# A change to a kernel

A Trainium2 kernel in raw Bass. Each change is traced through the code before it is run; then its result is given, and at the end why.

## The inputs

The reference program's inputs, by name, type and shape:

~~~text
x: float32 [6250, 128]
src: int32 [106250]
dst: int32 [106250]
edge_attr_128: float32 [106250, 128]
L0_gnn_phm_rule: float32 [4, 4, 4]
L0_gnn_W: float32 [4, 32, 32]
L0_gnn_bias: float32 [128]
L0_gnn_beta: float32 []
L1_gnn_W: float32 [128, 128]
L1_gnn_a: float32 [64]
~~~

## The kernel

This version passes the check below. Parts that the changes do not touch are left out, as marked.

~~~python
import concourse.bass as bass
from concourse import mybir
from contextlib import ExitStack
F32 = mybir.dt.float32
BF16 = mybir.dt.bfloat16
I32 = mybir.dt.int32
# ... lines 7 to 13 stand in the diff
                stage(s - lag, (s - lag) % unroll, (s - lag) // unroll)
    turns = (count - 1) // unroll
    first = -(-(max(lag for lag, _ in stages) + reach) // unroll)
    for s in range(first * unroll):
        static_step(s)
    with eng.Fori(first, turns) as i:
# ... lines 20 to 26 stand in the diff
        for lag, stage in stages:
            if 0 <= s - lag < count:
                stage(s - lag)
def apart(eng):
    eng.nop(nofuse=True)
def later(item, n):
    return not isinstance(item, int) or item >= n
def gnn_kernel(nc, x_in, src_in, dst_in, ea_in, rule_in, w0_in, bias_in, beta_in, w1_in, a_in, out):
    N, D = x_in.shape
    E = src_in.shape[0]
    PH = rule_in.shape[0]
    DB = D // PH
    HD = a_in.shape[0] // 2
    H = D // HD
    GB = 4
    GE = GB * P
    RING = 8
    NG = -(-E // (GE * RING)) * RING
# ... lines 45 to 47 left out
    NT = -(-N // P)
    LAST = N - (NT - 1) * P
    NBAT = -(-NT // GB)
    TW = D + 2 * H
    IN_BANK = 3
# ... lines 53 to 55 left out
    WIN = GE
# ... lines 57 to 60 left out
    WGT = 4
    HRING = 4
    assert NT % GB == 1 and (NBAT - 1) % WXB == 0 and WGT == WXB and NG % RING == 0
    ctx = ExitStack()
    with ctx:
        def sb(name, shape, dt=F32):
            return ctx.enter_context(nc.sbuf_tensor(name, shape, dt))
        def sem(name):
            return ctx.enter_context(nc.semaphore(name))
        def sems(name, n):
            return [sem(f"{name}{i}") for i in range(n)]
# ... lines 72 to 75 left out
        ident = sb("ident", [P, P])
# ... lines 77 to 82 left out
        head_pick = sb("head_pick", [P, H])
# ... lines 84 to 104 left out
        nodes = sb("nodes", [P, NT, D])
        hn = sb("hn", [P, 2, GB, D])
        hn_row = hn[:, :, :, :].rearrange("p u t d -> p u (t d)")
        hT = sb("hT", [P, 2, GE])
        stats = sb("stats", [P, NT, 6])
        mean_2 = sb("mean_2", [P, NT])
        spread_v = sb("spread_v", [P, NT])
        newton = sb("newton", [P, NT])
        norm = sb("norm", [P, 2, NT])
# ... lines 114 to 121 stand in the diff
        def over(buffer):
            flat = buffer[:, :, :] if len(buffer.shape) == 3 else buffer[:, :, :, :].rearrange("p a b c -> p a (b c)")
            return flat.rearrange("p a b -> p (a b)")[:, 0:CT * P].rearrange("p (t e) -> p t e", e=P)
        acc = sb("acc", [P, 2, N + WIN])
        msg = sb("msg", [P, RING, GB, TW])
        meta_g = sb("meta_g", [P, RING, 2 * GB], I32)
        flags = sb("flags", [P, 2, HALF * GE + 1], BF16)
        window = sb("window", [P, RING, GB, H])
# ... lines 130 to 132 left out
        drop = sb("drop", [P, RING])
        scale = sb("scale", [P, RING])
        carried = sb("carried", [P, 2])
        wgt = sb("wgt", [P, WGT, GB, D])
        prod = sb("prod", [P, 2, GB, D])
        onehot = sb("onehot", [P, RING, GB, P])
# ... lines 139 to 144 stand in the diff
        dst_i, prev_i, src_i = (over(b).bitcast(I32) for b in (pos, elu_e, fin))
        dst_f, src_f, start_f = (over(b) for b in (aggT, hT, seg_max))
        sums = ctx.enter_context(nc.psum_tensor("sums", [P, 2, 2, WIN], F32))
        row_psum = sums[:, 1, 0, :]
# ... lines 149 to 155 stand in the diff
        self_pool = sem("self_pool")
        pads_in = sem("pads_in")
        edges_in = sem("edges_in")
        weights_in = sem("weights_in")
        x_loaded = sems("x_loaded", LDX)
# ... lines 161 to 180 left out
        ln0_h = sems("ln0_h", WXB)
        ln0_part = sem("ln0_part")
        ln0_sum = sems("ln0_sum", WXB)
        h_stored = sems("h_stored", WXB)
# ... lines 185 to 190 left out
        mid_agg = sem("mid_agg")
        mid_out = sem("mid_out")
        mid_h = sem("mid_h")
        mid_hT_psum = sem("mid_hT_psum")
        mid_hT = sem("mid_hT")
        mid_wx_psum = sem("mid_wx_psum")
# ... lines 197 to 212 stand in the diff
                flagged=sems(f"flagged{k}_", 2),
                loaded=sems(f"loaded{k}_", (RING, 0)[k]),
                windowed=sems(f"windowed{k}_", (0, RING)[k]),
                gathered=sems(f"gathered{k}_", (HRING, RING)[k]),
# ... lines 217 to 224 left out
                weighed=sem(f"weighed{k}"),
                onehots=sem(f"onehots{k}"),
                onehotsT=sem(f"onehotsT{k}"),
                spread=sem(f"spread{k}"),
                targets=sem(f"targets{k}"),
                logits=sem(f"logits{k}"),
                multiplied=sem(f"multiplied{k}"),
                summed=sem(f"summed{k}"),
                merged=sem(f"merged{k}"),
                factored=sem(f"factored{k}"),
                acts=sem(f"acts{k}"),
            )
        L0, L1 = layer_sems(0), layer_sems(1)
        NE_DMA = 9
# ... lines 239 to 246 stand in the diff
            parts = (word % OFF, word // OFF % OFF, word // (OFF * OFF))
            return [0] + [nc.s_assert_within(eng.snap(x), 0, WIN - P, skip_runtime_bounds_check_because=
                                             "9 bits each, made by a min with WIN - P") for x in parts]
        @block.sync
        def _(sp):
# ... lines 252 to 254 left out
            for k in range(LDX - 1):
                sp.dma_start(nodes[:, k * step:(k + 1) * step, :],
# ... lines 257 to 259 left out
            sp.dma_start(nodes[0:LAST, NT - 1, :], x_in[(NT - 1) * P:N, :]).then_inc(x_loaded[LDX - 1], 16)
# ... lines 261 to 277 left out
            sp.dma_start(bias_all[:, :], bias_in.rearrange("(a d) -> a d", a=1).to_broadcast([P, D])).then_inc(weights_in, 16)
            sp.dma_start(beta[:, :], beta_in.rearrange("(a d) -> a d", a=1).to_broadcast([P, 1])).then_inc(weights_in, 16)
# ... lines 280 to 302 left out
            def store_h(b, u, use):
                sp.wait_ge(ln0_h[u], use + 1)
                if isinstance(b, int) and b == NBAT - 1:
                    sp.dma_start(h_dram[b * GE:N, :], wgt[0:LAST, u, 0, :]).then_inc(h_stored[u], 16)
                else:
                    sp.dma_start(h_dram[bass.ds(b * GE, GE), :].rearrange("(t p) d -> p t d", p=P),
                                 wgt[:, u, :, :]).then_inc(h_stored[u], 16)
            sweep(sp, NBAT, WXB, [(0, store_h)])
            def load_lists(g, s, use, k):
                half = slice(s, s + HALF)
                if later(g, RING):
                    sp.wait_ge(k["onehots"], g - (RING - HALF))
# ... lines 315 to 323 left out
                sp.dma_start(meta_g[:, half, :], meta[:, bass.ds(g, HALF), :]).then_inc(k["listed"][s // HALF], 16)
            def load_flags(g, s, k, rows):
                if later(g, RING):
                    sp.wait_ge(k["dropped"], g - (RING - HALF))
# ... lines 328 to 331 left out
            def load0(g, s, use):
                if s % HALF == 0:
                    load_lists(g, s, use, L0)
                if later(g, RING):
                    sp.wait_ge(L0["multiplied"], g - (RING - 1))
# ... lines 337 to 355 left out
            def store_wx(b, u, use):
                sp.wait_ge(mid_wx, b + 1)
                if isinstance(b, int) and b == NBAT - 1:
                    sp.dma_start(wx_dram[b * GE:N, :], msg[0:LAST, u, 0, :]).then_inc(wx_stored[u], 16)
# ... lines 360 to 362 left out
            sweep(sp, NBAT, WXB, [(0, store_wx)])
            sp.wait_ge(packed_ready, 1)
            def load1(g, s, use):
                if s % HALF == 0:
                    load_lists(g, s, use, L1)
                if isinstance(g, int) and g == 0:
                    for u in range(WXB):
                        sp.wait_ge(wx_stored[u], 16 * ((NBAT - 1 - u) // WXB + 1))
                if later(g, RING):
                    sp.wait_ge(L1["targets"], g - (RING - 1))
                first = sp.value_load(blk_row[0:1, 1, bass.ds(g * GB, 1)], min_val=0, max_val=N - 1)
                offset = offsets(sp, g)
                for b in range(GB):
                    sp.dma_start(window[:, s, b, :], wx_dram[bass.ds(first + offset[b], P), D + H:TW]).then_inc(L1["windowed"][s], 16)
            def flags1(g, s, use):
# ... lines 378 to 393 stand in the diff
            left = max(E - g * GE, 0)
            return (left >= P) + (left % P > 0)
        @block.gpsimd
        def _(pool):
# ... lines 398 to 400 left out
            pool.memset(ident[:, :], 0.0).then_inc(self_pool, 1)
# ... lines 402 to 404 left out
            pool.memset(head_pick[:, :], 0.0).then_inc(self_pool, 1)
            pool.wait_ge(self_pool, 5)
            pool.affine_select(out=ident[:, :], in_=ident[:, :], pattern=[[-1, P]], compare_op=ALU.not_equal,
# ... lines 408 to 416 left out
            pool.affine_select(out=head_spread[:, :], in_=head_spread[:, :], pattern=[[1, D]], compare_op=ALU.is_ge,
                               fill=0.0, base=0, channel_multiplier=-HD).then_inc(self_pool, 1)
            pool.wait_ge(self_pool, 10)
            pool.affine_select(out=head_mask[:, :], in_=head_mask[:, :], pattern=[[HD, H]], compare_op=ALU.is_ge,
                               fill=0.0, base=HD - 1, channel_multiplier=-1).then_inc(self_pool, 1)
            pool.affine_select(out=head_spread[:, :], in_=head_spread[:, :], pattern=[[-1, D]], compare_op=ALU.is_ge,
                               fill=0.0, base=HD - 1, channel_multiplier=HD).then_inc(self_pool, 1)
# ... lines 424 to 431 left out
            def batch_numbers(b, u, done):
                n = 1 if isinstance(b, int) and b == NBAT - 1 else GB
                apart(pool)
                pool.tensor_copy(norm_b[:, u, :, 0:n], norm[:, :, bass.ds(b * GB, n)]).then_inc(done, 1)
# ... lines 436 to 439 left out
            def residual(b, u, use):
                if u not in DVE_SLOTS:
                    pool.wait_ge(ln0_h[u], use + 1)
                    apart(pool)
                    last = isinstance(b, int) and b == NBAT - 1
                    t = GB if not last else 1
                    tiles = nodes[:, bass.ds(b * GB, t), :] if not last else nodes[:, b * GB:b * GB + 1, :]
                    pool.tensor_tensor(tiles, tiles, wgt[:, u, 0:t, :], ALU.add).then_inc(ln0_sum[u], 1)
# ... lines 448 to 451 left out
            def gather0(g, s, use):
                pool.wait_ge(L0["listed"][s // HALF], 16 * (use + 1))
                if later(g, HRING):
                    pool.wait_ge(L0["lifted"], g - (HRING - 1))
                apart(pool)
                for b in range(GB):
                    pool.indirect_dma_start(hg[:, s % HRING, b, :], None, h_dram,
                                            bass.IndirectOffsetOnAxis(ap=meta_g[:, s, b:b + 1], axis=0)
                                            ).then_inc(L0["gathered"][s % HRING], 16)
            sweep_edges(pool, [(0, gather0)])
            def polish0(b):
                w = LAST if b == NBAT - 1 else GE
# ... lines 464 to 466 left out
                pool.tensor_tensor(diff[:, b % 2, 0:w], acc[:, 1, b * GE:b * GE + w], ring_h[:, b % HRING, 0:w], ALU.mult
                                   ).then_inc(mid_near, 1)
            straight(NBAT, [(0, polish0)])
            def gather1(g, s, use):
                pool.wait_ge(L1["listed"][s // HALF], 16 * (use + 1))
                if later(g, RING):
                    pool.wait_ge(L1["multiplied"], g - (RING - 1))
                apart(pool)
                for b in range(GB):
                    pool.indirect_dma_start(msg[:, s, b, :], None, wx_dram,
                                            bass.IndirectOffsetOnAxis(ap=meta_g[:, s, b:b + 1], axis=0)
                                            ).then_inc(L1["gathered"][s], 16)
# ... lines 479 to 492 stand in the diff
                if u not in DVE_SLOTS:
                    act.wait_ge(ln0_numbers, b + 1)
# ... lines 495 to 497 left out
                    apart(act)
                    for t in range(1 if isinstance(b, int) and b == NBAT - 1 else GB):
                        ins = act.activation(wgt[:, u, t, :], nodes[:, bass.ds(b * GB + t, 1), :].rearrange("p a d -> p (a d)"),
                                             ACT.Relu, bias=norm_b[:, u, 1, t:t + 1], scale=norm_b[:, u, 0, t:t + 1])
                    ins.then_inc(ln0_h[u], 1)
            act.wait_ge(const_ready, 1)
            meta_t = meta[:, :, :].rearrange("p (t g) k -> p t g k", t=CT)
            for t in range(CT):
                act.wait_ge(table_T, 2 * t + 1)
                act.activation(meta_t[:, t, :, 0:GB], bank[2][:, 0:P].rearrange("p (g b) -> p g b", b=GB), ACT.Copy
                               ).then_inc(table_out, 1)
                act.wait_ge(table_T, 2 * t + 2)
# ... lines 510 to 524 stand in the diff
                apart(act)
                act.activation(carried[:, :], acc[:, :, bass.ds(node, 1)].rearrange("p k a -> p (k a)"), ACT.Copy,
# ... lines 527 to 537 stand in the diff
            for u in range(WXB):
                if u not in DVE_SLOTS:
                    act.wait_ge(ln0_sum[u], (NBAT - 1 - u) // WXB + 1)
            def weigh0(g, s, use):
                act.wait_ge(L0["unturned"], g + 1)
                if later(g, WGT):
                    act.wait_ge(L0["summed"], g - (WGT - 1))
                act.activation(wgt[:, s % WGT, :, :], bank[2][:, :].rearrange("p (b d) -> p b d", b=GB), ACT.Exp)
                if later(g, 1):
                    act.wait_ge(L0["multiplied"], g)
                act.activation(wgt_psum, bank[2][:, :], ACT.Exp).then_inc(L0["weighed"], 1)
                act.wait_ge(L0["dropped"], g + 1)
                act.activation(scale[:, s:s + 1], drop[:, s:s + 1], ACT.Exp).then_inc(L0["factored"], 1)
            def merge0(g, s, use):
                merge(g, s, use, L0, None)
            def lift0(g, s, use):
                turn = 2 * use + (s >= HRING)
                act.wait_ge(L0["gathered"][s % HRING], 64 * (turn + 1))
                if later(g, 1):
                    act.wait_ge(L0["added"], g)
                act.activation(row_psum, ring_h[:, s % HRING, :], ACT.Copy).then_inc(L0["lifted"], 1)
            sweep_edges(act, [(5, merge0), (0, lift0), (3, weigh0)])
            act.wait_ge(L0["merged"], NG)
            def seed0(b):
                w = LAST if b == NBAT - 1 else GE
                if b >= HRING:
                    act.wait_ge(mid_out, b - HRING + 1)
                near = ring_h[:, b % HRING, 0:w]
                act.activation(near, acc[:, 1, b * GE:b * GE + w], ACT.Ln).then_inc(mid_log, 1)
                act.wait_ge(mid_log, b + 1)
                act.activation(bank[b % HRING][:, 0:w], near, ACT.Exp, scale=-1.0)
                act.activation(near, near, ACT.Exp, scale=-1.0).then_inc(mid_seed, 1)
            straight(NBAT, [(0, seed0)])
            act.wait_ge(normed, 2)
            def h1(b):
                if b >= 2:
                    act.wait_ge(mid_hT_psum, b - 1)
                for t in range(1 if b == NBAT - 1 else GB):
                    n = b * GB + t
                    ins = act.activation(hn[:, b % 2, t, :], nodes[:, n, :], ACT.Relu,
                                         bias=norm[:, 1, n:n + 1], scale=norm[:, 0, n:n + 1])
                ins.then_inc(mid_h, 1)
            straight(NBAT, [(0, h1)])
            def weigh1(g, s, use):
# ... lines 582 to 584 left out
                act.activation(head_wgt, logit_d[:, s % 2, :], ACT.Exp).then_inc(L1["headed"], 1)
                if later(g, WGT):
                    act.wait_ge(L1["summed"], g - (WGT - 1))
                act.activation(wgt[:, s % WGT, :, :].rearrange("p b (h d) -> p (b h) d", h=H),
                               logit_d[:, s % 2, :].rearrange("p (k a) -> p k a", a=1).to_broadcast([P, GB * H, HD]),
                               ACT.Exp).then_inc(L1["weighed"], 1)
                act.activation(scale[:, s:s + 1], bank[3][:, 64 + s:65 + s], ACT.Exp).then_inc(L1["factored"], 1)
            def spread1(g, s, use):
                act.wait_ge(L1["onehotsT"], g + 1)
# ... lines 594 to 619 stand in the diff
            links = [0]
            def link(ins):
                links[0] += 1
                ins.then_inc(setup_dve, 1)
                dve.wait_ge(setup_dve, links[0])
            def statistics(b):
                apart(dve)
                for t in range(1 if isinstance(b, int) and b == NBAT - 1 else GB):
                    ins = dve.bn_stats(stats[:, bass.ds(b * GB + t, 1), :].rearrange("p a k -> p (a k)"),
                                       nodes[:, bass.ds(b * GB + t, 1), :].rearrange("p a d -> p (a d)"))
                ins.then_inc(measured, 1)
            def norm_all_nodes():
# ... lines 632 to 634 left out
                link(dve.tensor_tensor(v, stats[:, :, 2], stats[:, :, 5], ALU.add))
# ... lines 636 to 675 left out
            def h0(b, u, use):
                if u in DVE_SLOTS:
# ... lines 678 to 684 left out
                    for t in range(GB):
                        ins = dve.tensor_scalar(run_max[:, 0, t * D:(t + 1) * D],
                                                nodes[:, bass.ds(b * GB + t, 1), :].rearrange("p a d -> p (a d)"),
                                                norm_b[:, u, 0, t:t + 1], norm_b[:, u, 1, t:t + 1], ALU.mult, ALU.add)
                    ins.then_inc(ln0_part, 1)
                    dve.wait_ge(ln0_part, 3 * made + 1)
                    lnx = run_max[:, 0, :].rearrange("p (t d) -> p t d", d=D)
                    dve.tensor_scalar(wgt[:, u, :, :], lnx, 0.0, None, ALU.max).then_inc(ln0_h[u], 1)
                    tiles = nodes[:, bass.ds(b * GB, GB), :]
                    dve.scalar_tensor_tensor(tiles, lnx, 0.0, tiles, ALU.max, ALU.add).then_inc(ln0_part, 2)
# ... lines 695 to 709 left out
            dve.tensor_scalar(beta_ident[:, :], ident[:, :], beta[:, 0:1], None, ALU.mult).then_inc(beta_ready, 1)
            for j in range(2):
                ins = dve.tensor_scalar(a_heads[:, j * H:(j + 1) * H], head_mask[:, :], a_col[:, j:j + 1], None, ALU.mult)
            ins.then_inc(a_made, 1)
            dve.wait_ge(aug_psum, 1)
            dve.tensor_copy(w1_aug[:, 0:D], bank[0][:, 0:D])
            dve.tensor_copy(w1_aug[:, D:TW], bank[0][:, D:TW]).then_inc(aug_ready, 1)
            def one_hot(g, s, use, k):
                if later(g, RING):
                    dve.wait_ge(k["summed"], g - (RING - 1))
                dve.wait_ge(k["listed"][s // HALF], 16 * (use + 1))
                key = meta_g[:, s, GB:2 * GB].bitcast(F32)
                for b in range(GB):
                    ins = dve.tensor_scalar(onehot[:, s, b, :], iota_f[:, :], key[:, b:b + 1], None, ALU.is_equal)
                ins.then_inc(k["onehots"], 1)
            def segment_max(g, s, use, k, n, data):
                par = s % 2
                run = run_max[0:n, par, :] if k is L0 else head_run
                run_end = run_max[0:n, 1 - par, GE - 1:GE] if k is L0 else seg_max[0:n, 1 - par, GE - 1:GE]
                lo = s % HALF * GE
                flag = flags[0:n, s // HALF, lo:lo + GE + 1]
                dve.wait_ge(k["flagged"][s // HALF], 16 * (use + 1))
                if isinstance(g, int) and g == 0:
                    before = -BIG
                else:
                    dve.wait_ge(k["dropped"], g)
                    before = run_end
                dve.tensor_tensor_scan(run, flag[:, 0:GE], data, before, ALU.add, ALU.max
                                       ).then_inc(k["scanned"], 1)
                dve.wait_ge(k["scanned"], 2 * g + 1)
                dve.tensor_tensor_scan(seg_max[0:n, par, ::-1], flag[:, GE:0:-1], run[:, ::-1], -BIG,
                                       ALU.add, ALU.max).then_inc(k["scanned"], 1)
                dve.wait_ge(k["scanned"], 2 * g + 2)
                if not (isinstance(g, int) and g == 0):
                    if later(g, RING):
                        dve.wait_ge(k["factored"], g - (RING - 1))
                    dve.scalar_tensor_tensor(drop[0:n, s:s + 1], run_end, seg_max[0:n, par, 0:1],
                                             flag[:, 0:1], ALU.subtract, ALU.add).then_inc(k["dropped"], 1)
                else:
                    dve.memset(drop[0:n, s:s + 1], 0.0).then_inc(k["dropped"], 1)
# ... lines 750 to 758 left out
            def maxima0(g, s, use):
                par = s % 2
# ... lines 761 to 766 left out
            def products0(g, s, use):
                if later(g, 2):
                    dve.wait_ge(L0["summed"], g - 1)
                dve.wait_ge(L0["weighed"], g + 1)
                dve.tensor_tensor(prod[:, s % 2, :, :], wgt_psum.rearrange("p (b d) -> p b d", b=GB), msg[:, s, :, 0:D],
                                  ALU.mult).then_inc(L0["multiplied"], 1)
            def one_hot0(g, s, use):
                if later(g, RING):
                    dve.wait_ge(L0["summed"], g - (RING - 1))
# ... lines 776 to 778 left out
                dve.tensor_tensor(onehot[:, s, :, :], steps, key, ALU.is_equal).then_inc(L0["onehots"], 1)
# ... lines 780 to 783 left out
            def part_of_bias(ins):
                parts[0] += 1
                ins.then_inc(bias_step, 1)
# ... lines 787 to 797 left out
            dve.wait_ge(L0["merged"], NG)
            def divide0(b):
# ... lines 800 to 804 left out
                dve.scalar_tensor_tensor(ring_h[:, b % HRING, 0:w], near, -1.0, acc[:, 0, b * GE:b * GE + w],
                                         ALU.mult, ALU.mult).then_inc(mid_agg, 1)
            def finish0(b):
                last = b == NBAT - 1
# ... lines 809 to 811 left out
                tiles = nodes[0:rows, b * GB:b * GB + t, :]
# ... lines 813 to 822 left out
            def hT1(b, u, use):
# ... lines 824 to 827 left out
                dve.tensor_copy(hT[:, u % 2, 0:w], bank[u % 2][:, 0:w]).then_inc(mid_hT, 1)
            def wx1(b, u, use):
# ... lines 830 to 832 left out
                if not (isinstance(b, int) and b == NBAT - 1):
                    dve.tensor_copy(msg[:, u, IN_BANK, :], sums[:, u % 2, 1, 0:TW])
                t = 1 if isinstance(b, int) and b == NBAT - 1 else IN_BANK
                dve.tensor_copy(msg[:, u, 0:t, :], bank[2 + u % 2][:, 0:t * TW].rearrange("p (t d) -> p t d", d=TW)
                                ).then_inc(mid_wx, 1)
            sweep(dve, NBAT, WXB, [(1, hT1), (3, wx1)])
            def one_hot1(g, s, use):
                one_hot(g, s, use, L1)
            def logits1(g, s, use):
                dve.wait_ge(L1["gathered"][s], 64 * (use + 1))
                dve.wait_ge(L1["targets"], g + 1)
                if later(g, 1):
                    dve.wait_ge(L1["logits"], 2 * g)
                dve.tensor_tensor(logit_v[:, :].rearrange("p (b h) -> p b h", h=H),
                                  bank[2][:, 0:GB * H].rearrange("p (b h) -> p b h", h=H),
                                  msg[:, s, :, D:D + H], ALU.add).then_inc(L1["logits"], 1)
                dve.wait_ge(L1["logits"], 2 * g + 1)
                dve.scalar_tensor_tensor(logit[:, s % WGT, :], logit_v[:, :], 0.2, logit_v[:, :], ALU.mult, ALU.max
                                         ).then_inc(L1["logits"], 1)
            def maxima1(g, s, use):
                dve.wait_ge(L1["msgT"], g + 1)
                segment_max(g, s, use, L1, H, bank[1][0:H, :])
            def shift1(g, s, use):
                dve.wait_ge(L1["unturned"], g + 1)
                if later(g, 2):
                    dve.wait_ge(L1["weighed"], g - 1)
                dve.tensor_tensor(logit_d[:, s % 2, :], logit[:, s % WGT, :], bank[3][:, 0:GB * H], ALU.subtract
                                  ).then_inc(L1["shifted"], 1)
            def products1(g, s, use):
                if later(g, 2):
                    dve.wait_ge(L1["summed"], g - 1)
                dve.wait_ge(L1["headed"], g + 1)
                head = head_wgt.rearrange("p (b h a) -> p b h a", h=H, a=1).to_broadcast([P, GB, H, HD])
# ... lines 866 to 906 stand in the diff
            pe.wait_ge(dst_rows, 1)
            pe.matmul(bank[0][:, 0:CT], group_pick[:, :], dst_f[:, :, 0], start=True, stop=True).then_inc(base_found, 1)
            pe.wait_ge(src_rows, 1)
            pe.wait_ge(key_rows, 1)
            for t in range(CT):
                if t:
                    pe.wait_ge(table_out, 2 * t - 1)
                pe.transpose(bank[2][:, 0:P], src_f[:, t, :], ident[:, :]).then_inc(table_T, 1)
                if t:
                    pe.wait_ge(table_out, 2 * t)
                pe.transpose(bank[3][:, 0:P], dst_f[:, t, :], ident[:, :]).then_inc(table_T, 1)
            pe.wait_ge(weights_in, 16 * W_DMA)
            pe.wait_ge(a_made, 1)
            pe.transpose(bank[0][:, 0:D], w1[:, :], ident[:, :])
            pe.matmul(bank[0][:, D:TW], w1[:, :], a_heads[:, :], start=True, stop=True).then_inc(aug_psum, 1)
            pe.wait_ge(aug_ready, 1)
            pe.wait_ge(packed_ready, 1)
# ... lines 924 to 940 stand in the diff
                pe.wait_ge(L0["added"], g + 1)
                if later(g, 2):
                    pe.wait_ge(L0["shifted"], g - 1)
                for b in range(GB):
                    ins = pe.matmul(bank[s % 2][:, b * P:(b + 1) * P], msg[:, s, b, 0:D], beta_ident[:, :],
                                    start=True, stop=True)
                ins.then_inc(L0["msgT"], 1)
            def unturn0(g, s, use):
                pe.wait_ge(L0["shifted"], g + 1)
                if later(g, 1):
                    pe.wait_ge(L0["weighed"], g)
                for b in range(GB):
                    ins = pe.transpose(bank[2][:, b * P:(b + 1) * P], diff[:, s % 2, b * P:(b + 1) * P], ident[:, :])
                ins.then_inc(L0["unturned"], 1)
            def sums0(g, s, use):
                segment_sums(g, s, L0)
# ... lines 957 to 960 left out
            def layer_out(b):
                last = b == NBAT - 1
# ... lines 963 to 965 left out
                elif b == 0:
                    pe.wait_ge(L0["merged"], NG)
                pe.matmul(sums[0:rows, b % 2, 0, 0:t * D], ones_parts[:, 0:rows],
                          bias_parts[:, 0:t, :].rearrange("p t d -> p (t d)"), start=True, stop=False, skip_group_check=True)
                pe.wait_ge(mid_agg, b + 1)
                for i in range(t):
                    ins = pe.matmul(sums[0:rows, b % 2, 0, i * D:(i + 1) * D],
                                    ring_h[:, b % HRING, i * P:i * P + rows], phm[:, :, :].rearrange("p j b -> p (j b)"),
                                    start=False, stop=(i == t - 1), skip_group_check=True)
                ins.then_inc(mid_out, 1)
            straight(NBAT, [(0, layer_out)])
            def turn_h(b, u, use):
# ... lines 978 to 980 left out
                for t in range(1 if isinstance(b, int) and b == NBAT - 1 else GB):
                    ins = pe.transpose(bank[u][:, t * P:(t + 1) * P], hn[:, u, t, :], ident[:, :])
                ins.then_inc(mid_hT_psum, 1)
            def layer_in(b, u, use):
# ... lines 985 to 989 left out
                for t in range(1 if isinstance(b, int) and b == NBAT - 1 else GB):
                    where = sums[:, u, 1, 0:TW] if t == IN_BANK else bank[2 + u][:, t * TW:(t + 1) * TW]
                    ins = pe.matmul(where, hT[:, u, t * P:(t + 1) * P], w1_aug[:, :], start=True, stop=True)
                ins.then_inc(mid_wx_psum, 1)
            sweep(pe, NBAT, 2, [(1, turn_h), (2, layer_in)])
            pe.wait_ge(mid_wx, NBAT)
            def onehotT1(g, s, use):
                pe.wait_ge(L1["onehots"], g + 1)
                if later(g, 1):
                    pe.wait_ge(L1["spread"], g)
                for b in range(GB):
                    ins = pe.transpose(bank[0][:, b * P:(b + 1) * P], onehot[:, s, b, :], ident[:, :])
                ins.then_inc(L1["onehotsT"], 1)
            def targets1(g, s, use):
                pe.wait_ge(L1["spread"], g + 1)
                pe.wait_ge(L1["windowed"][s], 16 * GB * (use + 1))
                if later(g, 1):
                    pe.wait_ge(L1["logits"], 2 * g - 1)
                for b in range(GB):
                    ins = pe.matmul(bank[2][:, b * H:(b + 1) * H], onehotT[:, s % 2, b * P:(b + 1) * P], window[:, s, b, :],
                                    start=True, stop=True)
                ins.then_inc(L1["targets"], 1)
            def turn1(g, s, use):
                pe.wait_ge(L1["logits"], 2 * g + 2)
                if later(g, 1):
                    pe.wait_ge(L1["scanned"], 2 * g - 1)
                for b in range(GB):
                    ins = pe.transpose(bank[1][0:H, b * P:(b + 1) * P], logit[:, s % WGT, b * H:(b + 1) * H], ident[:, :])
                ins.then_inc(L1["msgT"], 1)
            def unturn1(g, s, use):
                pe.wait_ge(L1["dropped"], g + 1)
                if later(g, 1):
                    pe.wait_ge(L1["shifted"], g)
                if later(g, 1):
                    pe.wait_ge(L1["factored"], g)
                pe.matmul(bank[3][:, 64 + s:65 + s], head_spread[:, :], drop[0:H, s:s + 1], start=True, stop=True)
# ... lines 1026 to 1047 stand in the diff
    import numpy as _np
    import concourse.bacc as _bacc
    from concourse.bass_utils import run_bass_kernel_spmd as _run
# ... lines 1051 to 1063 left out
~~~

## The check

Each version is built for the chip and then run in the instruction-level simulator with its race detector on. The run must end, and the outputs must be finite and agree with the reference within bounds. A version can fail by a data race, a semaphore race, a deadlock, NaN or inf, wrong values, a read of memory that it has not written, or a refusal by the build. The simulator fills memory that was never written with NaN and refuses most reads of bytes that still belong to an earlier tile.

## Change 1, to the kernel above

~~~diff
--- before.py
+++ after.py
@@ -7,7 +7,7 @@
 ALU = mybir.AluOpType
 ACT = mybir.ActivationFunctionType
 P = 128
-def sweep(eng, count, unroll, stages, reach=2):
+def sweep(eng, count, unroll, stages, reach=2, until=None):
     def static_step(s):
         for lag, stage in stages:
             if 0 <= s - lag < count:
@@ -20,7 +20,7 @@
         for u in range(unroll):
             for lag, stage in stages:
                 stage(i * unroll + (u - lag), (u - lag) % unroll, i if u >= lag else i - 1)
-    for s in range(turns * unroll, count + max(lag for lag, _ in stages)):
+    for s in range(turns * unroll, until or count + max(lag for lag, _ in stages)):
         static_step(s)
 def straight(count, stages):
     for s in range(count + max(lag for lag, _ in stages)):
@@ -114,8 +114,9 @@
         norm_b = sb("norm_b", [P, WXB, 2, GB])
         ring_h = sb("ring_h", [P, HRING, GE])
         hg = ring_h[:, :, :].rearrange("p r (b d) -> p r b d", d=D)
-        inv_head = sb("inv_head", [P, GB * H])
+        inv_head = sb("inv_head", [P, 2, GB * H])
         aggT = ring_h[:, 2:4, :]
+        FIN = 4
         pos = sb("pos", [P, 2, GE])
         elu_e = sb("elu_e", [P, 2, GE])
         fin = sb("fin", [P, 2, GE])
@@ -139,6 +140,8 @@
         onehotT = sb("onehotT", [P, 2, GE])
         bias_hi, bias_mid, bias_lo = (hn[:, 0, i, :].bitcast(BF16)[:, 0:D] for i in range(3))
         bias_rest = hn[:, 1, 0, :]
+        res = onehot[:, 0:FIN, :, :].rearrange("p s b d -> p s (b d)")
+        above = wgt[:, :, :, :].rearrange("p s b d -> p s (b d)")
         logit_v = sb("logit_v", [P, GB * H])
         logit = sb("logit", [P, WGT, GB * H])
         logit_d = sb("logit_d", [P, 2, GB * H])
@@ -149,7 +152,9 @@
         wgt_psum = sums[:, 1, 1, :]
         head_wgt = sums[:, 1, 0, 0:GB * H]
         head_run = sums[0:H, 1, 1, :]
-        bank = [ctx.enter_context(nc.psum_tensor(f"bank{i}", [P, GE], F32)) for i in range(4)]
+        banks = ctx.enter_context(nc.psum_tensor("banks", [P, 4, GE], F32))
+        bank = [banks[:, i, :] for i in range(4)]
+        own_sums, spare_sums = sums[:, 0, :, :], banks[:, 0:3:2, :]
         iota_psum = bank[3][:, 0:P]
         LDX = 5
         const_ready = sem("const_ready")
@@ -197,16 +202,16 @@
         mid_wx = sem("mid_wx")
         wx_stored = sems("wx_stored", WXB)
         pads_stored = sem("pads_stored")
-        fin_num = sem("fin_num")
-        fin_den = sem("fin_den")
         fin_psum = sem("fin_psum")
         fin_inv = sem("fin_inv")
         fin_y = sem("fin_y")
         fin_neg = sem("fin_neg")
         fin_exp = sem("fin_exp")
         fin_pos = sem("fin_pos")
+        fin_above = sem("fin_above")
+        fin_sum = sem("fin_sum")
         fin_out = sem("fin_out")
-        out_stored = sems("out_stored", 2)
+        out_stored = sems("out_stored", 4)
         def layer_sems(k):
             return dict(
                 listed=sems(f"listed{k}_", 2),
@@ -239,8 +244,13 @@
         W_DMA = 3 + 2 * PH + H
         self_res = sem("self_res")
         packed_ready = sem("packed_ready")
-        def sweep_edges(eng, stages):
-            sweep(eng, NG, RING, stages, reach=RING)
+        def sweep_edges(eng, stages, until=None):
+            sweep(eng, NG, RING, stages, reach=RING, until=until)
+        def extent(b):
+            return (1, LAST) if b == NBAT - 1 else (GB, P)
+        def last(stage, back, **where):
+            g = NG - 1 - back
+            stage(g, g % RING, g // RING, **where)
         block = ctx.enter_context(nc.Block())
         def offsets(eng, g):
             word = eng.value_load(packed[0:1, bass.ds(g, 1)], min_val=0, max_val=(WIN - P) * (1 + OFF + OFF * OFF))
@@ -378,16 +388,17 @@
                 if s % HALF == 0:
                     load_flags(g, s, L1, H)
             sweep_edges(sp, [(0, load1), (2, flags1)])
-            def store_out(b, u, use):
+            def store_out(b):
+                t, r = extent(b)
                 sp.wait_ge(fin_out, b + 1)
-                if isinstance(b, int) and b == NBAT - 1:
-                    sp.dma_start(out[b * GE:N, :], fin[0:LAST, u, 0:D]).then_inc(out_stored[u], 16)
+                if t == 1:
+                    sp.dma_start(out[b * GE:N, :], res[0:r, b % FIN, 0:D]).then_inc(out_stored[b % FIN], 16)
                 else:
-                    sp.dma_start(out[bass.ds(b * GE, GE), :].rearrange("(t p) d -> p t d", p=P),
-                                 fin[:, u, :].rearrange("p (t d) -> p t d", d=D)).then_inc(out_stored[u], 16)
-            sweep(sp, NBAT, 2, [(0, store_out)])
-            for u in range(2):
-                sp.wait_ge(out_stored[u], 16 * ((NBAT + 1 - u) // 2))
+                    sp.dma_start(out[b * GE:(b + 1) * GE, :].rearrange("(t p) d -> p t d", p=P),
+                                 res[:, b % FIN, :].rearrange("p (t d) -> p t d", d=D)).then_inc(out_stored[b % FIN], 16)
+            straight(NBAT, [(0, store_out)])
+            for u in range(FIN):
+                sp.wait_ge(out_stored[u], 16 * ((NBAT - 1 - u) // FIN + 1))
         def loads0(g):
             if (g + 1) * GE <= E:
                 return 1
@@ -479,14 +490,12 @@
             for u in range(WXB):
                 pool.wait_ge(wx_stored[u], 16 * ((NBAT - 1 - u) // WXB + 1))
             sweep_edges(pool, [(0, gather1)])
-            def denominators(b, u, use):
-                if later(b, 2):
-                    pool.wait_ge(fin_psum, b - 1)
-                apart(pool)
-                w = LAST if isinstance(b, int) and b == NBAT - 1 else GE
-                pool.tensor_copy(hT[:, u, 0:w], acc[:, 1, bass.ds(b * GE, w)]).then_inc(fin_den, 1)
-            pool.wait_ge(L1["merged"], NG)
-            sweep(pool, NBAT, 2, [(0, denominators)])
+            def residual_sum(b):
+                if b % 2:
+                    pool.wait_ge(fin_above, b // 2 + 1)
+                    tiles = above[:, b % FIN, :].rearrange("p (t d) -> p t d", d=D)
+                    pool.tensor_tensor(tiles, tiles, nodes[:, b * GB:(b + 1) * GB, :], ALU.add).then_inc(fin_sum, 1)
+            straight(NBAT, [(0, residual_sum)])
         @block.scalar
         def _(act):
             def h0(b, u, use):
@@ -510,15 +519,14 @@
                 act.activation(meta_t[:, t, :, GB:2 * GB].bitcast(F32), bank[3][:, 0:P].rearrange("p (g b) -> p g b", b=GB),
                                ACT.Copy).then_inc(table_out, 1)
             sweep(act, NBAT, WXB, [(0, h0)])
-            def merge(g, s, use, k, read_out):
-                par = 0
+            def merge(g, s, use, k, read_out, where=own_sums):
                 if not (isinstance(g, int) and g == 0):
                     node = act.value_load(blk_row[0:1, 1, bass.ds(g * GB, 1)], min_val=0, max_val=N - 1)
                 act.wait_ge(k["summed"], g + 1)
                 if isinstance(g, int) and g == 0:
                     if read_out is not None:
                         act.wait_ge(read_out, NBAT)
-                    act.activation(acc[:, :, 0:WIN], sums[:, par, :, :], ACT.Copy).then_inc(k["merged"], 1)
+                    act.activation(acc[:, :, 0:WIN], where, ACT.Copy).then_inc(k["merged"], 1)
                     return
                 act.wait_ge(k["factored"], g + 1)
                 act.wait_ge(k["merged"], g)
@@ -527,11 +535,11 @@
                                scale=scale[:, s:s + 1]).then_inc(k["acts"], 1)
                 act.wait_ge(k["acts"], g)
                 apart(act)
-                act.activation(acc[:, 0, bass.ds(node, 1)], sums[:, par, 0, 0:1], ACT.Identity,
+                act.activation(acc[:, 0, bass.ds(node, 1)], where[:, 0, 0:1], ACT.Identity,
                                bias=carried[:, 0:1])
-                act.activation(acc[:, 1, bass.ds(node, 1)], sums[:, par, 1, 0:1], ACT.Identity,
+                act.activation(acc[:, 1, bass.ds(node, 1)], where[:, 1, 0:1], ACT.Identity,
                                bias=carried[:, 1:2])
-                act.activation(acc[:, :, bass.ds(node + 1, WIN - 1)], sums[:, par, :, 1:WIN], ACT.Copy
+                act.activation(acc[:, :, bass.ds(node + 1, WIN - 1)], where[:, :, 1:WIN], ACT.Copy
                                ).then_inc(k["merged"], 1)
             act.wait_ge(weights_in, 16 * W_DMA)
             act.wait_ge(blk_loaded, 16)
@@ -594,26 +602,30 @@
                 if later(g, 2):
                     act.wait_ge(L1["targets"], g - 1)
                 act.activation(onehotT[:, s % 2, :], bank[0][:, :], ACT.Copy).then_inc(L1["spread"], 1)
-            def merge1(g, s, use):
-                merge(g, s, use, L1, mid_agg)
-            sweep_edges(act, [(5, weigh1), (1, spread1), (7, merge1)])
-            def elu(b, u, use):
+            def merge1(g, s, use, where=own_sums):
+                merge(g, s, use, L1, mid_agg, where)
+            sweep_edges(act, [(5, weigh1), (1, spread1), (7, merge1)], until=NG + 2)
+            last(weigh1, 2)
+            last(merge1, 4)
+            last(weigh1, 1)
+            last(merge1, 3, where=spare_sums)
+            last(merge1, 2)
+            last(weigh1, 0)
+            last(merge1, 1, where=spare_sums)
+            last(merge1, 0)
+            def elu(b):
+                t, r = extent(b)
+                y = ring_h[0:r, b % HRING, 0:t * D]
+                below = bank[b % HRING][0:r, 0:t * D]
                 act.wait_ge(fin_y, b + 1)
-                if later(b, 2):
-                    act.wait_ge(fin_out, b - 1)
-                w = D if isinstance(b, int) and b == NBAT - 1 else GE
-                r = LAST if isinstance(b, int) and b == NBAT - 1 else P
-                act.activation(elu_e[0:r, u, 0:w], aggT[0:r, u, 0:w], ACT.Relu, scale=-1.0).then_inc(fin_neg, 1)
+                if b % 2:
+                    if b >= FIN:
+                        act.wait_ge(fin_out, b - FIN + 1)
+                    act.activation(above[0:r, b % FIN, 0:t * D], y, ACT.Relu).then_inc(fin_above, 1)
+                act.activation(below, y, ACT.Relu, scale=-1.0).then_inc(fin_neg, 1)
                 act.wait_ge(fin_neg, b + 1)
-                act.activation(elu_e[0:r, u, 0:w], elu_e[0:r, u, 0:w], ACT.Exp, scale=-1.0).then_inc(fin_exp, 1)
-            def numerators(b, u, use):
-                if later(b, 2):
-                    act.wait_ge(fin_psum, b - 1)
-                apart(act)
-                w = LAST if isinstance(b, int) and b == NBAT - 1 else GE
-                act.activation(hn_row[:, u, 0:w], acc[:, 0, bass.ds(b * GE, w)], ACT.Copy).then_inc(fin_num, 1)
-            act.wait_ge(L1["merged"], NG)
-            sweep(act, NBAT, 2, [(2, elu), (0, numerators)])
+                act.activation(below, below, ACT.Exp, scale=-1.0).then_inc(fin_exp, 1)
+            straight(NBAT, [(0, elu)])
         @block.vector
         def _(dve):
             dve.memset(nodes[:, NT - 1, :], 0.0).then_inc(node_pad, 1)
@@ -866,41 +878,51 @@
                 dve.tensor_tensor(prod[:, s % 2, :, :].rearrange("p b (h d) -> p b h d", h=H), head,
                                   msg[:, s, :, 0:D].rearrange("p b (h d) -> p b h d", h=H), ALU.mult
                                   ).then_inc(L1["multiplied"], 1)
-            sweep_edges(dve, [(6, products1), (3, logits1), (5, shift1), (4, maxima1), (0, one_hot1)])
-            def divide(b, u, use):
-                last = isinstance(b, int) and b == NBAT - 1
-                t = 1 if last else GB
-                w, r = t * D, (LAST if last else P)
+            sweep_edges(dve, [(6, products1), (3, logits1), (5, shift1), (4, maxima1), (0, one_hot1)], until=NG + 2)
+            last(products1, 3)
+            last(shift1, 2)
+            last(maxima1, 1)
+            last(logits1, 0)
+            last(products1, 2)
+            last(shift1, 1)
+            last(maxima1, 0)
+            last(products1, 1)
+            last(shift1, 0)
+            last(products1, 0)
+            def divide(b):
+                t, r = extent(b)
+                inv = inv_head[0:r, b % 2, 0:t * H]
+                y = ring_h[0:r, b % HRING, 0:t * D]
+                den = sums[0:r, b % 2, b // 2 % 2, 0:t * D].rearrange("p (k d) -> p k d", d=HD)[:, :, 0:1]
                 dve.wait_ge(fin_psum, b + 1)
-                if later(b, 1):
-                    dve.wait_ge(fin_y, b)
-                dve.reciprocal(inv_head[0:r, 0:t * H], bank[2 + u][0:r, 0:t * H]).then_inc(fin_inv, 1)
-                if later(b, 2):
-                    dve.wait_ge(fin_exp, b - 1)
-                    dve.wait_ge(fin_pos, b - 1)
+                dve.reciprocal(inv.rearrange("p (k a) -> p k a", a=1), den).then_inc(fin_inv, 1)
+                if b >= HRING:
+                    dve.wait_ge(fin_exp, b - HRING + 1)
+                    dve.wait_ge(fin_pos, (b - HRING) // 2 + 1)
                 dve.wait_ge(fin_inv, b + 1)
-                dve.tensor_tensor(aggT[0:r, u, 0:w].rearrange("p (k d) -> p k d", d=HD),
-                                  bank[u][0:r, 0:w].rearrange("p (k d) -> p k d", d=HD),
-                                  inv_head[0:r, 0:t * H].rearrange("p (k a) -> p k a", a=1).to_broadcast([r, t * H, HD]),
+                dve.tensor_tensor(y.rearrange("p (k d) -> p k d", d=HD),
+                                  bank[b % HRING][0:r, 0:t * D].rearrange("p (k d) -> p k d", d=HD),
+                                  inv.rearrange("p (k a) -> p k a", a=1).to_broadcast([r, t * H, HD]),
                                   ALU.mult).then_inc(fin_y, 1)
-            def finish1(b, u, use):
-                last = isinstance(b, int) and b == NBAT - 1
-                t = 1 if last else GB
-                w, r = t * D, (LAST if last else P)
-                tiles = nodes[:, b * GB:b * GB + 1, :] if last else nodes[:, bass.ds(b * GB, GB), :]
-                if later(b, 2):
-                    dve.wait_ge(fin_out, b - 1)
-                dve.wait_ge(fin_y, b + 1)
-                dve.scalar_tensor_tensor(pos[0:r, u, 0:w].rearrange("p (t d) -> p t d", d=D),
-                                         aggT[0:r, u, 0:w].rearrange("p (t d) -> p t d", d=D), 0.0, tiles[0:r],
-                                         ALU.max, ALU.add).then_inc(fin_pos, 1)
-                dve.wait_ge(fin_pos, b + 1)
+                if b % 2 == 0:
+                    if b >= FIN:
+                        dve.wait_ge(fin_out, b - FIN + 1)
+                    dve.wait_ge(fin_y, b + 1)
+                    dve.scalar_tensor_tensor(above[0:r, b % FIN, 0:t * D].rearrange("p (t d) -> p t d", d=D),
+                                             y.rearrange("p (t d) -> p t d", d=D), 0.0,
+                                             nodes[0:r, b * GB:b * GB + t, :], ALU.max, ALU.add).then_inc(fin_pos, 1)
+            def finish1(b):
+                t, r = extent(b)
+                if b % 2:
+                    dve.wait_ge(fin_sum, b // 2 + 1)
+                else:
+                    dve.wait_ge(fin_pos, b // 2 + 1)
                 dve.wait_ge(fin_exp, b + 1)
-                if later(b, 2):
-                    dve.wait_ge(out_stored[u], 16 * use)
-                dve.scalar_tensor_tensor(fin[0:r, u, 0:w], elu_e[0:r, u, 0:w], -1.0, pos[0:r, u, 0:w], ALU.add, ALU.add
-                                         ).then_inc(fin_out, 1)
-            sweep(dve, NBAT, 2, [(1, divide), (2, finish1)])
+                if b >= FIN:
+                    dve.wait_ge(out_stored[b % FIN], 16 * (b // FIN))
+                dve.scalar_tensor_tensor(res[0:r, b % FIN, 0:t * D], bank[b % HRING][0:r, 0:t * D], -1.0,
+                                         above[0:r, b % FIN, 0:t * D], ALU.add, ALU.add).then_inc(fin_out, 1)
+            straight(NBAT, [(0, divide), (2, finish1)])
         @block.tensor
         def _(pe):
             pe.wait_ge(const_ready, 1)
@@ -924,17 +946,17 @@
             for par in range(1):
                 for j in range(2):
                     ins = pe.matmul(sums[:, par, j, :], zero_row[0:1, 0:P], zero_row[0:1, :], start=True, stop=True)
-            def segment_sums(g, s, k):
+            def segment_sums(g, s, k, where=own_sums, free=0):
                 par = s % 2
                 offset = offsets(pe, g)
                 pe.wait_ge(k["onehots"], g + 1)
                 pe.wait_ge(k["multiplied"], g + 1)
                 if later(g, 1):
-                    pe.wait_ge(k["merged"], g)
+                    pe.wait_ge(k["merged"], g - free)
                 for b in range(GB):
                     off = offset[b]
                     for j, (what, slot) in enumerate(((prod, par), (wgt, s % WGT))):
-                        ins = pe.matmul(sums[:, 0, j, bass.ds(off, P)], what[:, slot, b, :], onehot[:, s, b, :],
+                        ins = pe.matmul(where[:, j, bass.ds(off, P)], what[:, slot, b, :], onehot[:, s, b, :],
                                         start=(b == 0), stop=(b == GB - 1), skip_group_check=True)
                 ins.then_inc(k["summed"], 1)
             def turn0(g, s, use):
@@ -1026,22 +1048,31 @@
                 for b in range(GB):
                     ins = pe.transpose(bank[3][:, b * H:(b + 1) * H], seg_max[0:H, s % 2, b * P:(b + 1) * P], ident[0:H, 0:H])
                 ins.then_inc(L1["unturned"], 1)
-            def sums1(g, s, use):
-                segment_sums(g, s, L1)
-            sweep_edges(pe, [(4, turn1), (1, onehotT1), (7, sums1), (2, targets1), (4, unturn1)])
-            def turn_out(b, u, use):
-                last = isinstance(b, int) and b == NBAT - 1
-                pe.wait_ge(fin_num, b + 1)
-                pe.wait_ge(fin_den, b + 1)
-                if later(b, 2):
-                    pe.wait_ge(fin_y, b - 1)
-                r = LAST if last else P
-                for t in range(1 if last else GB):
-                    pe.transpose(bank[u][0:r, t * D:(t + 1) * D], hn_row[:, u, t * P:t * P + r], ident[:, :])
-                    ins = pe.matmul(bank[2 + u][0:r, t * H:(t + 1) * H], hT[:, u, t * P:t * P + r], head_pick[:, :],
-                                    start=True, stop=True)
+            def sums1(g, s, use, where=own_sums, free=0):
+                segment_sums(g, s, L1, where, free)
+            sweep_edges(pe, [(4, turn1), (1, onehotT1), (7, sums1), (2, targets1), (4, unturn1)], until=NG + 2)
+            last(turn1, 1)
+            last(sums1, 4)
+            last(unturn1, 1)
+            last(turn1, 0)
+            pe.wait_ge(L1["spread"], NG)
+            pe.wait_ge(L1["logits"], 2 * NG)
+            last(sums1, 3, where=spare_sums, free=1)
+            last(sums1, 2, free=1)
+            last(unturn1, 0)
+            last(sums1, 1, where=spare_sums, free=1)
+            last(sums1, 0, free=1)
+            def turn_out(b):
+                t, r = extent(b)
+                if b >= HRING:
+                    pe.wait_ge(fin_out, b - HRING + 1)
+                for i in range(t):
+                    at = b * GE + i * P
+                    pe.transpose(sums[0:r, b % 2, b // 2 % 2, i * D:(i + 1) * D], acc[:, 1, at:at + r], ident[:, :])
+                    ins = pe.transpose(bank[b % HRING][0:r, i * D:(i + 1) * D], acc[:, 0, at:at + r], ident[:, :])
                 ins.then_inc(fin_psum, 1)
-            sweep(pe, NBAT, 2, [(1, turn_out)])
+            pe.wait_ge(L1["merged"], NG)
+            straight(NBAT, [(0, turn_out)])
 _INS = ["x", "src", "dst", "edge_attr_128", "L0_gnn_phm_rule", "L0_gnn_W", "L0_gnn_bias", "L0_gnn_beta",
         "L1_gnn_W", "L1_gnn_a"]
 def kernel(**inputs):
~~~

### Trace

1. The hunks in order, no judgement.
 - `sweep` gains `until`, which replaces the end of its static tail.
 - `inv_head` gets two slots. `FIN = 4` is new. `res` views `onehot` slots 0..3 and `above` views all four `wgt` slots.
 - The four `bank` tensors become one `banks` [P,4,GE]. `own_sums` is `sums[:, 0]`, and `spare_sums` is banks 0 and 2.
 - Semaphores: `fin_num` and `fin_den` go, `fin_above` and `fin_sum` come, `out_stored` becomes four.
 - `sweep_edges` takes `until`; `extent` and `last` are new.
 - SP: `store_out` runs straight, out of `res`.
 - Pool: the denominator copies become `residual_sum` for odd batches.
 - ACT: `merge` takes `where`; the last layer-1 steps are hand ordered; `elu` works in PSUM.
 - DVE: the last steps are hand ordered; `divide` and `finish1` are rewritten.
 - PE: `segment_sums` takes `where` and `free`; the tail is hand ordered; `turn_out` transposes straight from `acc`.

2. Is each group handled exactly once? Let n = NG. With `until=NG + 2` the last static step is s = n+1, so a stage of lag L reaches g = n+1-L, leaving backs L-3..0.
 - Lag 7 leaves 4..0: `sums1` and `merge1` have five `last` calls each.
 - Lag 6 leaves 3..0: `products1` has four.
 - Lag 5 leaves 2..0: `weigh1` and `shift1` have three each.
 - Lag 4 leaves 1,0: `turn1`, `unturn1` and `maxima1` have two each.
 - Lag 3 leaves 0: `logits1` has one. Lags 0 to 2 are complete.
 The counts agree.

3. Does the new order deadlock?
 - PE `turn1` back 1 needs `logits` 2n-2 and `scanned` 2n-5, both from the sweeps.
 - `sums1` back 4 needs `multiplied` n-4 and `merged` n-5, also from the sweeps.
 - `unturn1` back 1 needs `dropped` n-1 (DVE's third tail call), `shifted` n-2 (its second) and `factored` n-2 (ACT's first).
 - `turn1` back 0 needs `logits` 2n, from DVE's fourth call.
 - `sums1` back 2 needs `merged` n-4, from merge back 4, whose own `summed` n-4 exists.
 - `unturn1` back 0 needs `dropped` n, `shifted` n-1 and `factored` n-1. ACT weigh back 1 gives the last of these after merge back 4.
 - `sums1` back 1 needs `multiplied` n-1 and `merged` n-3.
 - `sums1` back 0 needs `multiplied` n, thus `headed` n from weigh back 0. ACT reaches that after merge back 2, which needs `summed` n-2.
 The printed waits form no cycle. Lines 582 to 584 of `weigh1` are left out; a `multiplied` g wait there would also be met.

4. Are the accumulator banks free when reused? Own holds backs 4, 2, 0 and spare holds 3, 1, on both PE and ACT.
 - With `free=1`, back 2 waits `merged` n-4, after merge back 4 has read own.
 - Back 1 waits n-3, after merge back 3 has read spare.
 - Back 0 waits n-2, after merge back 2.
 - The first spare use follows `pe.wait_ge(L1["spread"], NG)` for bank 0 and `pe.wait_ge(L1["logits"], 2 * NG)` for bank 2.
 Bank reuse closes.

5. Does a merge out of spare read unwritten words? It reads columns 1..511. Bank 0 was filled by the transposes of `onehotT1`. Bank 2 was filled by `unturn0`, four 128-column transposes over 128 partitions. `start=(b == 0)` clears bits and leaves data, as the Trainium skill states in "PSUM — Partial Sum Buffer", so uncovered columns stay finite, as in own. Closed for NaN.

6. What else did `merged >= g` protect? `segment_sums` reads two stationary operands: `((prod, par), (wgt, s % WGT))`. Its waits are `onehots`, `multiplied` and `merged`; there is none on `weighed`. Who orders the ACT write of `wgt` before the matmul in layer 1?
 - `weigh1` first writes `head_wgt` and increments `headed`. It then issues a separate activation into `wgt[:, s % WGT]`, which increments `weighed`.
 - `products1` waits only for `headed` g+1, so `multiplied` g+1 says nothing about the `wgt` write.
 - In the old sweep, merge(g-1) runs at step g+6 and weigh(g) at step g+5. Hence `merged >= g` implied that the `wgt` write of g was over, ACT being a strict FIFO.
 The protection was carried by that wait, and `free=1` shifts it by one merge.

7. Test each tail sum. The ACT order is weigh 2, merge 4, weigh 1, merge 3, merge 2, weigh 0, merge 1, merge 0.
 - Back 4 waits `merged` n-5, merge back 5 at step n+1. Weigh back 4 ran at step n. Safe.
 - Back 3 waits the same n-5. Weigh back 3 is at step n+1 too, but listed before `merge1`. Safe.
 - Back 2 waits n-4, merge back 4, after weigh back 2. Safe.
 - Back 1 waits n-3, merge back 3, after weigh back 1. Safe.
 - Back 0 waits `merged` n-2, merge back 2, which stands before `last(weigh1, 0)`. Not covered.

8. Is back 0 covered by another path? Before it PE waits for `spread` n, `logits` 2n, `dropped` n, `shifted` n-1, `factored` n-1 and `multiplied` n. `factored` n-1 belongs to weigh back 1. `multiplied` n comes from products back 0, which waited on `headed` n, incremented before the `wgt` activation. `shift1` back 0 waits `weighed` n-2. No chain contains `weighed` n, `factored` n or `merged` n-1. So the PE matmul with `what=wgt`, slot (n-1) % 4, has no order with the ACT write of [P, GB, D] to that slot. It is a read-write race in SBUF. In time they are close: after `headed`, ACT streams 512 elements into `wgt` while DVE streams 512 through the product.

9. The output part, briefly.
 - PE waits `merged` NG before `turn_out`, so `onehot`, `wgt`, the banks and `sums[:, 1]` are quiet by then.
 - Denominator banks go (0,0), (1,0), (0,1), (1,1) for b = 0..3; b = 4 waits `fin_out` 1.
 - `den` takes column 0 of each HD run, giving t*H values that match `inv`.
 - `y` slot reuse at b = 4 waits `fin_exp` 1 and `fin_pos` 1; at b = 5, `fin_exp` 2 covers both ACT reads.
 - Odd `above` passes ACT, `fin_above`, Pool, `fin_sum`, DVE; Pool touches SBUF only. The last batch is even if WXB is even, whose value is left out.
 - `res` reuse at b = 4 waits `out_stored[0]` at 16.
 No second fault appears.

10. Weighing: counts, bank reuse, tail order and output pipeline hold. The lost ordering of the last group's `wgt` write against its sum matmul exists on every schedule as a missing edge, and a race detector should report it. Values could still come out right if ACT finished first, so a data race is the forecast.

Verdict before the run: it fails with a data race (chance of passing: 8 in 100).

### Result

The version failed with a data race.

~~~text
RaceCondition: Single-core race (core 0)
READ(wgt) without proper synchronization with prior op WRITE(wgt) which is Activation instruction #3440, but this READ is only synchronized with Activation instructions through #3439.
Prior Instruction I-6786 : ACT Activation wait:S[summed1]>=204 out=[dt.float32@wgt_set+1536:[[2048, 128], [1, 512]]] in=[dt.float32@logit_d_set+16:[[32, 128], [1, 16], [0, 32]], 0, 1, 0] func=ActivationFunctionType.Exp  update:S[weighed1]++1
Current Instruction I-14893 :  PE Matmult out=[dt.float32@sums_set+512:[[2048, 128], [1, 128]]] in=[dt.float32@onehot_set+3584:[[4096, 128], [1, 128]], dt.float32@wgt_set+1536:[[2048, 128], [1, 128]]] start_tensor_calc=True stop_tensor_calc=False tile_size=(128, 128) tile_position=(0, 0) 
~~~

## Trying a fix

Step 8 found it: ACT #3440 is group 207's `wgt` write (`summed1` 204 plus 3; slot 3 at 1536). PE's `onehot` offset 3584 is slot 7, hence back 0. One repair is to supply `weighed` NG before `last(sums1, 0, free=1)`; earlier sums are covered, so `free=1` can stay.

~~~diff
--- before.py
+++ after.py
@@ -1062,4 +1062,5 @@
             last(unturn1, 0)
             last(sums1, 1, where=spare_sums, free=1)
+            pe.wait_ge(L1["weighed"], NG)
             last(sums1, 0, free=1)
             def turn_out(b):
~~~

`weigh1` increments `weighed` once per group on its `wgt` activation, so NG covers the last write. No cycle arises: ACT reaches weigh back 0 after merge back 2, whose sum PE issued earlier, and before merge back 1. No memory is added. The remaining risk is a second fault, hidden until now, in the spare-bank merges or the rewritten output; steps 4 and 9 hold on reading, so a pass is likely. Chance of passing: 87 in 100.

The patched version passed the check.

It was not run on a chip. The one added wait cures the fault, and bank reuse, `free=1` and the output rewrite stay. It stands ahead of the call, so the offset load and the first `prod` matmul of the last sum also wait for `weighed`, which those two do not need. No other printed tail sum needs the same wait.

## Why change 1 failed

Engines run in parallel, so an operand that one writes and another reads needs a semaphore chain from that write; the Trainium skill's page "Trainium Architecture — The Big Picture" calls unsynced concurrent access a real hazard. Before the change, `pe.wait_ge(k["merged"], g)` gave that chain by ACT's issue order, though it names another buffer. For the last sum, `free=1` asks only for merge back 2, which ACT issues ahead of weigh back 0, so the chain is gone. A chip could therefore multiply with stale weights; not run there.

The trace in hindsight. Steps 6 to 8 decided it: the lost `merged` wait, the tail order, and the missing `weighed` path for back 0. Step 9 is false where it says of WXB "whose value is left out": the printed `WGT = 4` and `assert ... WGT == WXB` fix it at 4, and `(NBAT - 1) % WXB == 0` makes the last batch even. Step 6 is inexact where it says that `products1` waits only for `headed` g+1: it also waits for `summed` g-1, which does not order the `wgt` write of g, so the conclusion stands. Step 5 is incomplete where it says that the merge reads columns 1..511: it also reads column 0 through `where[:, 0, 0:1]` and `where[:, 1, 0:1]`. The first matmul of each sum, at offset 0, writes that column, so the conclusion stands. Step 3 touches the omitted start of `weigh1`; its remark there was conditional. The patched version keeps the tail order, both spare banks and the output pipeline, so its pass supports steps 3, 4 and 5 and the absence of a second fault in the simulator.

To carry over. When a buffer-reuse wait is relaxed, or the instructions whose issue order it leaned on are moved, check for each operand of the relaxed instruction whether that wait also carried its producer's completion, above all where the producer engine signals an earlier instruction than the one that writes the operand.
